# A change to a kernel

A Trainium2 kernel in raw Bass. Each change is traced through the code before it is run; then its result is given, and at the end why.

## The inputs

The reference program's inputs, by name, type and shape:

~~~text
x: float32 [3125, 256]
src: int32 [100000]
dst: int32 [100000]
edge_attr_3: float32 [100000, 3]
edge_attr_4: float32 [100000, 4]
edge_attr_8: float32 [100000, 8]
edge_weight: float32 [100000]
L0_gnn_W6: float32 [256, 256]
L0_gnn_b6: float32 [256]
L0_gnn_W7: float32 [256, 256]
L0_gnn_b7: float32 [256]
L0_gnn_Wp: float32 [256, 256]
L0_gnn_bp: float32 [256]
L1_gnn_w1_s: float32 [64, 64]
L1_gnn_w1_v: float32 [64, 64]
L1_gnn_wsc_s: float32 [64, 64]
L1_gnn_wsc_v: float32 [64, 64]
L1_gnn_w2_s: float32 [128, 64]
L1_gnn_w2_v: float32 [128, 64]
L1_gnn_fc_w1: float32 [8, 64]
L1_gnn_fc_w2: float32 [64, 64]
L1_gnn_fc_w3: float32 [64, 256]
L1_gnn_g_s: float32 [64]
L1_gnn_g_v: float32 [64]
L2_gnn_W: float32 [256, 256]
L2_gnn_a_src: float32 [8, 32]
L2_gnn_a_dst: float32 [8, 32]
L2_gnn_edge_W: float32 [256, 3]
L2_gnn_edge_b: float32 [256]
L2_gnn_bias: float32 [256]
L3_gnn_W: float32 [256, 256]
L3_gnn_b: float32 [256]
~~~

## The kernel

This version passes the check below. Parts that the changes do not touch are left out, as marked.

~~~python
from contextlib import ExitStack
import numpy as np
import concourse.bass as bass
from concourse import mybir
F32, I32, BF16 = mybir.dt.float32, mybir.dt.int32, mybir.dt.bfloat16
ALU, ACT, AX = mybir.AluOpType, mybir.ActivationFunctionType, mybir.AxisListType
def up(n, m):
    return -(-n // m) * m
P = 128
N, E, D = 3125, 100000, 256
NB = -(-N // P)
NPAD = NB * P
# ... lines 13 to 17 left out
H, HD = 8, 32
MUL = 64
NCD = up((E + (P - 1) * NB) // P, 8)
GS = 2
NUS = up((E + (GS * P - 1) * NB) // (GS * P), 16)
NCS = NUS * GS
RD, RS = 8, 16
D_IDX, D_DL, D_W, D_EA, D_ONE, D_DST = 0, 1, 2, 3, 6, 7
NO_DST = 4095.0
S_IDX, S_SL, S_SH, S_EA = 0, 1, 2, 6
TW = D + H
BIG = float(2.0 ** 100)
EPS0, EPS1 = 1e-12, 1e-5
class Signal:
    def __init__(self, sem):
        self.s, self.base = sem, 0
    def n(self, k):
        return self.base + k
    def over(self, k):
        self.base += k
class Slots:
# ... lines 39 to 42 left out
    def n(self, c, ring):
        return self.base[c % ring] + 16 * (c // ring + 1)
    def over(self, items, ring):
        for c in range(items):
            self.base[c % ring] += 16
# ... lines 48 to 55 left out
def program(nc, t, out):
    with ExitStack() as ctx:
# ... lines 58 to 63 left out
        def again(old, count):
            new = Signal(old.s)
            new.over(old.base + count)
# ... lines 67 to 73 left out
        ps = [ctx.enter_context(nc.psum_tensor(f"bank{i}", [P, 512], F32))[:, :] for i in range(8)]
        rec_d_dram, rec_s_dram = dram("rec_d", (P * NCD + PADS, RD)), dram("rec_s", (P * NCS + PADS, RS))
# ... lines 76 to 80 left out
        weights_dram = dram("weights_dram", (NCS, P, D))
        din_dram = dram("din_dram", (NB, P))
        ew_dram = dram("ew_dram", (4, D))
        JD, JS = up(NCD, P) // P, up(NUS, P) // P
        blk_d_dram, blk_s_dram = dram("blk_d_dram", (P, JD), I32), dram("blk_s_dram", (P, JS), I32)
        dl_dram, ea_dram = dram("dl_dram", (NCD, P), BF16), dram("ea_dram", (9, NCD, P), BF16)
        ident, iota = sb("ident", P), sb("iota", P)
        lane = sb("lane", 1)
        rec_d = sb("rec_d_sb", NCD * RD)
        big = sb("big", NCS * RS)
        acc = sb("acc", 2 * NCD * H)
        x = sb("x_res", NB * D)
        norm = sb("norm", max(NCD, NCS))
        idx_s, sl_s = sb("idx_s", NCS, I32), sb("sl_s", NCS)
# ... lines 95 to 97 left out
        ring = sb("ring", 6100)
# ... lines 99 to 101 left out
        recd3 = rec_d.rearrange("p (c r) -> p c r", r=RD)
        recd3i = rec_d.bitcast(I32).rearrange("p (c r) -> p c r", r=RD)
        def cut(buf, at, n, *dims):
            r = buf[:, at:at + n]
            if len(dims) == 2:
                r = r.rearrange("p (a b) -> p a b", a=dims[0])
            if len(dims) == 3:
                r = r.rearrange("p (a b c) -> p a b c", a=dims[0], b=dims[1])
            return r
# ... lines 111 to 122 left out
        def then_v(ins):
            ins.then_inc(v_step.s, 1)
            v_step.over(1)
            v.wait_ge(v_step.s, v_step.n(0))
        def then_a(ins):
            ins.then_inc(a_step.s, 1)
            a_step.over(1)
            a.wait_ge(a_step.s, a_step.n(0))
        met = signal("engines_met")
        def meet():
            for eng in (v, a, pe, g):
                eng.drain().then_inc(met.s, 1)
            for eng in (v, a, pe, g, sp):
                eng.wait_ge(met.s, met.n(4))
            met.over(4)
# ... lines 138 to 180 left out
        stage_s = acc[:, 0:EJ * RS].rearrange("p (j r) -> p j r", r=RS)
# ... lines 182 to 205 left out
        ones, before = small[:, 0:P], small[:, P:2 * P]
# ... lines 207 to 212 left out
        pad_s, pad_d = sl_s[:, 0:NCS], norm[:, 0:NCD]
# ... lines 214 to 219 left out
        def prepare_pool():
            g.iota(iota, [[1, P]], base=0, channel_multiplier=0,
                   allow_small_or_imprecise_dtypes=True).then_inc(made.s, 1)
            g.iota(lane, [[0, 1]], base=0, channel_multiplier=1,
# ... lines 224 to 228 left out
            g.memset(pad_d.rearrange("p (c r) -> p c r", r=RD)[:, :, D_DL], -1.0).then_inc(made.s, 1)
            g.memset(pad_d.rearrange("p (c r) -> p c r", r=RD)[:, :, D_DST], NO_DST).then_inc(made.s, 1)
            g.iota(number_s, [[1, JS]], base=0, channel_multiplier=JS,
                   allow_small_or_imprecise_dtypes=True).then_inc(number_made.s, 1)
            g.iota(number_d, [[1, JD]], base=0, channel_multiplier=JD,
# ... lines 234 to 257 left out
        def prepare_sync():
# ... lines 259 to 265 left out
            sp.dma_start(rec_s_dram[0:P * NCS].rearrange("(p n c) r -> p n (c r)", p=P, n=RS),
                         rows(pad_s, RS, NCS)).then_inc(prefilled.s, 16)
# ... lines 268 to 391 left out
        def count_vector(k, b):
# ... lines 393 to 395 left out
            v.tensor_tensor(cnt_lo[at_b % 2], rows(iota_p, BJ, P), lanes(key_lo[k][:, js], BJ, P), ALU.is_equal)
            v.tensor_tensor(cnt_hi[at_b % 2], rows(iota_p[:, 0:NB], BJ, NB), lanes(key_hi[k][:, js], BJ, NB),
                            ALU.is_equal).then_inc(counted_hot.s, 1)
        def start_vector(k, unit, ends):
# ... lines 400 to 403 left out
            v.drain().then_inc(totals.s, 1)
# ... lines 405 to 410 left out
            then_v(v.tensor_scalar(start, firsts, float(unit), None, ALU.mult))
            v.tensor_tensor(start, start, ps[0][:, 4 * NB:5 * NB], ALU.add).then_inc(start_ready.s, 1)
        def rank_vector(k, b):
# ... lines 414 to 416 left out
            v.tensor_tensor(hot_lo[at_b % 2], rows(iota_p, BJ, P), lanes(key_lo[k][:, js], BJ, P), ALU.is_equal)
            then_v(v.tensor_tensor(hot_hi[at_b % 2], rows(iota_p[:, 0:NB], BJ, NB), lanes(key_hi[k][:, js], BJ, NB),
                                   ALU.is_equal))
            v.tensor_tensor(hot_w[at_b % 2], hot_hi[at_b % 2].rearrange("p j (o k) -> p j o k", o=1)
                            .to_broadcast([P, BJ, 3, NB]),
                            w_part[:, :, js].rearrange("p s (j o) -> p j s o", o=1).to_broadcast([P, BJ, 3, NB]),
                            ALU.mult).then_inc(ranked_hot.s, 1)
            v.wait_ge(bcast_in.s(at_b, 2), bcast_in.n(at_b, 2))
            for q in range(BJ):
                at_q = (at_b % 2) * BJ + q
                ins = v.scalar_tensor_tensor(out=bcast[at_b % 2][:, q, :], in0=bcast[at_b % 2][:, q, :],
                                             scalar=key_f[k][:, b * BJ + q:b * BJ + q + 1], in1=lower_p,
                                             op0=ALU.is_equal, op1=ALU.mult, accum_out=earlier[:, at_q:at_q + 1])
            ins.then_inc(bcast_used.s, 1)
        def rows_vector(k, b, chunks):
# ... lines 432 to 434 left out
            then_v(v.tensor_tensor(picked_rows, hot_hi[at_b % 2],
                                   ps[4][:, 0:BJ * NB].rearrange("p (j k) -> p j k", j=BJ), ALU.mult))
# ... lines 437 to 444 left out
            if padded < BJ:
                n = BJ - padded
                then_v(v.tensor_scalar(place[:, 0:n], iota[:, 0:n], float(P * chunks + b * BJ + padded - EF), pad_lane,
                                       ALU.add, ALU.mult))
                then_v(v.tensor_tensor(place_hi[:, padded:BJ], place_hi[:, padded:BJ], place[:, 0:n], ALU.add))
            v.scalar_tensor_tensor(out=row_of[k][:, js], in0=place_lo, scalar=float(chunks), in1=place_hi,
                                   op0=ALU.mult, op1=ALU.add).then_inc(rows_ready.s, 1)
# ... lines 452 to 459 left out
        def prepare_vector():
# ... lines 461 to 463 left out
            v.drain().then_inc(consts.s, 1)
# ... lines 465 to 468 left out
            v.drain().then_inc(consts.s, 1)
            v.wait_ge(made.s, 2)
            v.tensor_scalar(ident, iota, lane[:, 0:1], None, ALU.is_equal)
            v.tensor_scalar(before, iota, lane[:, 0:1], None, ALU.is_gt)
            v.tensor_scalar(pad_lane, lane, float(P - 1), None, ALU.is_equal)
            v.tensor_scalar(ident_b, iota, lane[:, 0:1], None, ALU.is_equal)
            v.tensor_copy(iota_p, iota)
            then_v(v.tensor_scalar(lower_p, iota, lane[:, 0:1], None, ALU.is_lt))
# ... lines 477 to 482 left out
            field(stage_d[:, :, D_DL], dst_i, 0, P - 1)
# ... lines 484 to 486 left out
            v.drain().then_inc(fields_staged.s, 1)
# ... lines 488 to 502 left out
            start_vector(0, GS * P, ends_s)
            for b in range(NBATCH + 1):
# ... lines 505 to 507 left out
                if b >= 1:
                    rows_vector(0, b - 1, NCS)
# ... lines 510 to 524 left out
            v.drain().then_inc(deg_kept.s, 1)
        o = 0
        rec_b = cut(acc, o, 3 * P, 3, P)
        o += 3 * P
        rec_t = cut(acc, o, 2 * P, 2, P)
        o += 2 * P
        h1 = cut(acc, o, 2 * 512, 2, 512)
        o += 2 * 512
        h2 = cut(acc, o, 2 * 512, 2, 512)
        o += 2 * 512
        RW = 16
        w_out = cut(acc, o, RW * D, RW, D)
        o += RW * D
        fc1 = cut(acc, o, 512, 4, P)
        o += 512
        fc2, fc3 = acc[:, o:o + P], acc[:, o + P:o + P + D]
        o += P + D
        assert o <= DIN
        fc_all = acc[:, o - 512 - P - D:o]
        din_t, din_row = ring[0:NB, 5200:5200 + P], acc[:, DIN:DIN + NPAD]
# ... lines 545 to 552 left out
        NG = NCS // 8
        def mlp_vector():
# ... lines 555 to 557 left out
            then_v(v.tensor_scalar(fc3, fc3, 0.125, None, ALU.mult))
            v.tensor_scalar(fc3[:, 2 * MUL:3 * MUL], fc3[:, 2 * MUL:3 * MUL], 0.5773502691896258, None,
                            ALU.mult).then_inc(fc_scaled.s, 1)
# ... lines 561 to 591 left out
        def mlp_tensor():
            pe.wait_ge(deg_kept.s, 1)
            pe.wait_ge(fc_scaled.s, 1)
            for n in range(8 * NG + 14):
# ... lines 596 to 621 left out
                if 0 <= c < NCS:
# ... lines 623 to 633 left out
        def mlp_scalar():
            for n in range(8 * NG + 14):
# ... lines 636 to 658 left out
                if 0 <= c < NCS:
# ... lines 660 to 665 left out
                    a.mul(w_out[:, c % RW, 0:2 * MUL], ps[5 + c % 3][:, 0:2 * MUL],
# ... lines 667 to 689 left out
        def root_scalar(buf):
            a.wait_ge(var_ready.s, var_ready.n(1))
            a.activation(buf, buf, ACT.Sqrt).then_inc(root_ready.s, 1)
            var_ready.over(1)
        def reciprocal_of_root(buf):
            v.wait_ge(root_ready.s, root_ready.n(1))
            root_ready.over(1)
            then_v(v.reciprocal(buf, buf))
        def layernorm_vector():
# ... lines 699 to 706 left out
            for b in range(NB):
                ins = v.tensor_scalar(x3[:, b, :], x3[:, b, :], mv[:, b, 0:1], rstd[:, b:b + 1],
                                      ALU.subtract, ALU.mult)
            return ins
        def write_table(table, view):
            sp.wait_ge(table_ready.s, table_ready.n(1))
            sp.dma_start(table.rearrange("(b p) k -> p b k", p=P), view).then_inc(table_out.s, 16)
            table_ready.over(1)
            table_out.over(16)
        def load(buf, src):
            sp.dma_start(buf, src).then_inc(weights_in.s, 16)
            weights_in.over(16)
# ... lines 719 to 726 left out
                    ins.then_inc(col_turned.s, 1)
                b = n - 2
                if b >= 0:
                    pe.wait_ge(col_kept.s, col_kept.n(b + 1))
                    if b >= 4:
                        pe.wait_ge(col_ended.s, col_ended.n(b - 3))
                    for k in range(2):
                        ins = pe.matmul(ps[4 + b % 4][:, 0:width], turned[:, b % 4, k * P:(k + 1) * P], weight[:, k, :],
                                        start=(k == 0), stop=(k == 1))
                    ins.then_inc(col_product.s, 1)
        def linear_keep(b):
            a.wait_ge(col_turned.s, col_turned.n(b + 1))
            if b >= 4:
                a.wait_ge(col_product.s, col_product.n(b - 3))
            a.copy(turned[:, b % 4, :], ps[b % 4][:, 0:D]).then_inc(col_kept.s, 1)
        def linear_scalar():
            for b in range(NB):
                linear_keep(b)
        def linear_over():
            for s in (col_turned, col_kept, col_product, col_ended):
                s.over(NB)
        def relu_bias_vector(view, bias):
            for b in range(NB):
                v.wait_ge(col_product.s, col_product.n(b + 1))
                v.tensor_tensor(view[:, b, :], ps[4 + b % 4][:, 0:D], bias, ALU.add).then_inc(col_ended.s, 1)
                v.wait_ge(col_ended.s, col_ended.n(b + 1))
                ins = v.tensor_scalar(view[:, b, :], view[:, b, :], 0.0, None, ALU.max)
            return ins
        x_zeroed, x_in, rec_in = signal("x_zeroed"), signal("x_in"), signal("rec_in")
        hot_made, din_picked, normed = signal("hot_made"), signal("din_picked"), signal("normed")
        norm_squared, norm_rooted = signal("norm_squared"), signal("norm_rooted")
        weighed, summed, added = signal("weighed"), signal("summed"), signal("added")
        RG = 24
        spare = rows(iota.bitcast(BF16), 2, 2 * P)
        gathered = slots("gathered", RG)
        w6, w7, wp = (cut(wts, k * 512, 512, 2, D) for k in range(3))
        b6, b7, bp = (wts[:, 1536 + k * D:1536 + (k + 1) * D] for k in range(3))
# ... lines 764 to 770 stand in the diff
        NT = up(NCD, P) // P
        row_parts = [acc[:, NB * D + k * 3 * NT * P // 2:NB * D + (k + 1) * 3 * NT * P // 2].bitcast(BF16)
                     .rearrange("p (s e) -> p s e", s=3) for k in range(2)]
        row_left = ring[:, 5120:5120 + NT * P]
        rows_turned, rows_split = signal("rows_turned"), signal("rows_split")
        rows_out = [signal(f"rows_out{k}") for k in range(2)]
        row_fields = (D_EA, D_EA + 1, D_EA + 2, D_DL)
        def last_chunk(g_i):
            return min(g_i * P, NCD - P)
        def rows_tensor():
            pe.wait_ge(rec_in.s, 16)
            for f, where in enumerate(row_fields):
                for g_i in range(NT):
                    c0 = last_chunk(g_i)
                    ins = pe.transpose(ps[2 * f + g_i // 4][:, g_i % 4 * P:(g_i % 4 + 1) * P],
                                       recd3[:, c0:c0 + P, where], ident)
                ins.then_inc(rows_turned.s, 1)
        def rows_vector_parts():
            for f in range(4):
                v.wait_ge(rows_turned.s, f + 1)
                if f >= 2:
                    v.wait_ge(rows_out[f % 2].s, 16 * 6)
                part = row_parts[f % 2]
                halves = ((0, 4 * P, ps[2 * f]), (4 * P, NT * P, ps[2 * f + 1]))
                for lo, hi, bank in halves:
                    ins = v.tensor_copy(part[:, 0, lo:hi], bank[:, 0:hi - lo])
                then_v(ins)
                if f < 3:
                    for lo, hi, bank in halves:
                        ins = v.tensor_tensor(row_left[:, lo:hi], bank[:, 0:hi - lo], part[:, 0, lo:hi], ALU.subtract)
                    then_v(ins)
                    then_v(v.tensor_copy(part[:, 1, :], row_left))
                    then_v(v.tensor_tensor(row_left, row_left, part[:, 1, :], ALU.subtract))
                    then_v(v.tensor_copy(part[:, 2, :], row_left))
                v.drain().then_inc(rows_split.s, 1)
        def rows_sync():
            tail = NCD - (NT - 1) * P
            for f in range(4):
                sp.wait_ge(rows_split.s, f + 1)
                for s in range(3 if f < 3 else 1):
                    table = ea_dram[3 * s + f] if f < 3 else dl_dram
                    part = row_parts[f % 2][:, s, :]
                    sp.dma_start(table[0:(NT - 1) * P].rearrange("(g c) e -> c g e", c=P),
                                 part[:, 0:(NT - 1) * P].rearrange("c (g e) -> c g e", e=P)).then_inc(rows_out[f % 2].s, 16)
                    sp.dma_start(table[(NT - 1) * P:NCD], part[P - tail:P, (NT - 1) * P:NT * P]
                                 ).then_inc(rows_out[f % 2].s, 16)
        def first_sync():
            load(w6, two("L0_gnn_W6"))
            load(w7, two("L0_gnn_W7"))
            load(wp, two("L0_gnn_Wp"))
            load(b6, everywhere("L0_gnn_b6", D))
            load(b7, everywhere("L0_gnn_b7", D))
            load(bp, everywhere("L0_gnn_bp", D))
            sp.dma_start(rec_d, by_rank(rec_d_dram)).then_inc(rec_in.s, 16)
            sp.wait_ge(x_zeroed.s, 1)
            sp.dma_start(x3[:, 0:NB - 1, :],
                         t["x"][0:(NB - 1) * P, :].rearrange("(b p) k -> p b k", p=P)).then_inc(x_in.s, 16)
            sp.dma_start(x3[0:LAST, NB - 1, :], t["x"][(NB - 1) * P:N, :]).then_inc(x_in.s, 16)
            write_table(x_table, staged)
            rows_sync()
        def first_pool():
# ... lines 832 to 839 stand in the diff
                ).then_inc(gathered.s(c, RG), 16)
        def first_vector():
            v.memset(x, 0.0).then_inc(x_zeroed.s, 1)
            v.wait_ge(x_in.s, 32)
            v.memset(staged[:, :, D:TW], 0.0)
            then_v(v.tensor_copy(staged[:, :, 0:D], x3))
            v.tensor_copy(staged[:, :, D], deg_s[:, 0:NB]).then_inc(table_ready.s, 1)
            then_v(v.memset(acc0, 0.0))
            v.wait_ge(rec_in.s, 16)
            rows_vector_parts()
            v.wait_ge(din_in.s, 16)
            blk1, blk2 = Numbers(v, regs_v, blk_d_row, NB - 1), Numbers(v, regs_v2, blk_d_row, NB - 1)
            for n in range(NCD + 16):
                c = n - 2
# ... lines 854 to 860 stand in the diff
                if 0 <= c < NCD:
                    i = c // 8
                    if c % 8 == 0:
                        v.wait_ge(hot_made.s, hot_made.n(i + 1))
                        if i >= 1:
                            v.wait_ge(din_picked.s, din_picked.n(i))
                    ins = v.tensor_tensor(picked[:, c % 8, :], dst_hot[i % 3][:, c % 8, :],
                                          acc[:, bass.ds(blk2.at(c) * P + DIN, P)], ALU.mult)
                    if c % 8 == 7:
                        then_v(ins)
                        v.tensor_reduce(din_e, picked, AX.X, ALU.add).then_inc(din_picked.s, 1)
                        v.wait_ge(din_picked.s, din_picked.n(i + 1))
                        for k in range(8 * i, 8 * i + 8):
                            v.wait_ge(gathered.s(k, RG), gathered.n(k, RG))
                        r0, at8 = (8 * i) % RG, root[:, 8 * (i % 2):8 * (i % 2) + 8]
                        then_v(v.tensor_tensor(at8, xg[:, r0:r0 + 8, D], din_e, ALU.mult))
                        v.tensor_scalar(at8, at8, EPS0, None, ALU.add).then_inc(norm_squared.s, 1)
                c = n - 4
                if 0 <= c < NCD and c % 8 == 7:
                    i = c // 8
                    at8 = root[:, 8 * (i % 2):8 * (i % 2) + 8]
                    v.wait_ge(norm_rooted.s, norm_rooted.n(i + 1))
                    then_v(v.reciprocal(at8, at8))
                    v.tensor_tensor(norm[:, 8 * i:8 * i + 8], at8, recd3[:, 8 * i:8 * i + 8, D_W],
# ... lines 885 to 895 stand in the diff
                if 0 <= c < NCD and c % 8 == 7:
                    i = c // 8
                    at8 = root[:, 8 * (i % 2):8 * (i % 2) + 8]
                    a.wait_ge(norm_squared.s, norm_squared.n(i + 1))
# ... lines 900 to 910 stand in the diff
        def first_tensor():
# ... lines 912 to 923 stand in the diff
        first_vector()
# ... lines 925 to 932 stand in the diff
        def h6_vector():
            v.wait_ge(weights_in.s, weights_in.n(0))
            relu_bias_vector(h6, b6).then_inc(table_ready.s, 1)
        pe.wait_ge(weights_in.s, weights_in.n(0))
        linear_tensor(acc0, w6)
        linear_scalar()
        h6_vector()
# ... lines 940 to 980 stand in the diff
        wsc = wts[0:MUL, 128:128 + 2 * MUL]
        w2 = wts[:, 256:256 + 2 * MUL]
        gain_s, gain_v = wts[:, 384:384 + MUL], wts[:, 448:448 + MUL]
        def second_sync():
            sp.wait_ge(table_out.s, table_out.n(0))
            sp.dma_start(big[:, 0:NCS * RS], by_rank(rec_s_dram)).then_inc(rec_in.s, 16)
            load(w1[:, 0:MUL], t["L1_gnn_w1_s"])
            load(w1[:, MUL:2 * MUL], t["L1_gnn_w1_v"])
            load(wsc[:, 0:MUL], t["L1_gnn_wsc_s"])
            load(wsc[:, MUL:2 * MUL], t["L1_gnn_wsc_v"])
            load(w2[:, 0:MUL], t["L1_gnn_w2_s"])
            load(w2[:, MUL:2 * MUL], t["L1_gnn_w2_v"])
            load(gain_s, everywhere("L1_gnn_g_s", MUL))
            load(gain_v, everywhere("L1_gnn_g_v", MUL))
        second_sync()
        gather_pool(hg, h6_table, lambda c: recd3i[:, c, D_IDX:D_IDX + 1], NCD, R2)
# ... lines 997 to 1005 stand in the diff
        linear_scalar()
        then_v(relu_bias_vector(h7, b7))
        linear_over()
        meet()
        def residual_vector():
            for b in range(NB):
                v.wait_ge(col_product.s, col_product.n(b + 1))
                v.tensor_tensor(x3[:, b, :], x3[:, b, :], ps[4 + b % 4][:, 0:D], ALU.add).then_inc(col_ended.s, 1)
                v.wait_ge(col_ended.s, col_ended.n(b + 1))
                ins = v.tensor_tensor(x3[:, b, :], x3[:, b, :], bp, ALU.add)
            then_v(ins)
        linear_tensor(h7, wp)
        linear_scalar()
        residual_vector()
        linear_over()
        layernorm_vector()
        root_scalar(rstd)
        meet()
        acc1 = cut(acc, 0, NB * 512, NB, 512)
        turned1 = cut(ring, 0, 1024, 2, 512)
        neg_sl = norm[:, 0:NCS]
        keys_kept = signal("keys_kept")
        def vector_parts(bank, b):
            for q in range(4):
                part = x3[:, b, 0:MUL] if q == 0 else x3[:, b, MUL + q - 1:4 * MUL:3]
                ins = pe.transpose(bank[0:MUL, q * P:(q + 1) * P], part, ident)
            return ins
        def parts_product(bank, at0, cols, weights):
            for q in range(4):
                w = weights[:, 0:MUL] if q == 0 else weights[:, MUL:2 * MUL]
                ins = pe.matmul(bank[:, at0 + q * MUL:at0 + (q + 1) * MUL], cols[0:MUL, q * P:(q + 1) * P], w,
                                start=True, stop=True)
            return ins
        def y_sync():
            write_table(y_table, acc1[:, :, 0:D])
        def y_tensor():
# ... lines 1042 to 1059 left out
        def y_vector():
            v.wait_ge(rec_in.s, 32)
            v.tensor_copy(idx_s, recs3.bitcast(I32)[:, :, S_IDX])
            then_v(v.tensor_copy(sl_s, recs3[:, :, S_SL]))
            v.tensor_scalar(neg_sl, sl_s, -1.0, None, ALU.mult).then_inc(keys_kept.s, 1)
            for b in range(NB):
                v.wait_ge(col_product.s, col_product.n(b + 1))
                ins = v.tensor_scalar(acc1[:, b, 0:D], ps[2 + b % 2][:, 0:D], 0.125, None, ALU.mult)
                ins.then_inc(col_ended.s, 1)
            v.wait_ge(col_ended.s, col_ended.n(NB))
            v.drain().then_inc(table_ready.s, 1)
# ... lines 1071 to 1098 left out
        def third_sync():
# ... lines 1100 to 1106 left out
            for c in range(NCS):
# ... lines 1108 to 1110 left out
        def vector_part(eng, c):
            m = mid[:, c % 2, :]
            vec = m[:, 0:3 * P].rearrange("p (d s u) -> p d s u", d=3, s=2)
            return eng.tensor_tensor(vec[:, :, 0, :], rows(m[:, 512:576], 3, MUL),
                                     lanes(recs3[:, c, S_SH + 1:S_SH + 4], 3, MUL), ALU.mult)
        def third_pool():
            for n in range(NCS + 6):
                if n < NCS:
# ... lines 1119 to 1125 left out
                if c >= 0 and c % 2:
                    g.wait_ge(dotted.s, c + 1)
                    if c >= 2:
                        g.wait_ge(summed.s, summed.n(c - 1))
                    vector_part(g, c).then_inc(mids_g.s, 1)
        def third_scalar():
            a.wait_ge(keys_kept.s, 1)
            for n in range(NCS + 7):
                c = n - 7
                if c >= 0:
# ... lines 1136 to 1139 left out
                    for d in range(3):
                        ins = a.mul(dots[:, c % 2, d * MUL:(d + 1) * MUL], y[:, (1 + d) * MUL:(2 + d) * MUL],
# ... lines 1142 to 1144 left out
                if 0 <= c < NCS:
                    i, hot = c // 4, oh1[c // 4 % 2]
                    if c % 4 == 0 and i >= 2:
                        a.wait_ge(summed.s, summed.n(4 * i - 4))
                    ins = a.activation(hot[:, c % 4, :], iota, ACT.Abs, bias=neg_sl[:, c:c + 1])
                    if c % 4 == 3:
                        then_a(ins)
                        a.activation(hot, hot, ACT.Relu, bias=1.0, scale=-1.0).then_inc(hot_made.s, 1)
        def third_vector():
            then_v(v.memset(acc, 0.0))
            blk = Numbers(v, regs_v, blk_s_row, NB - 1)
            for n in range(NCS + 3):
                c = n
                if c < NCS:
# ... lines 1159 to 1164 left out
                    if c >= 2:
                        v.wait_ge(summed.s, summed.n(c - 1))
                    v.tensor_tensor(vec[:, :, 1, :], rows(w[:, MUL:2 * MUL], 3, MUL),
                                    slot[:, 2 * MUL:].rearrange("p (d u) -> p d u", d=3), ALU.mult)
                    v.wait_ge(reduced.s, c + 1)
                    v.tensor_tensor(m[:, 448:576], w[:, 2 * MUL:4 * MUL], slot[:, 0:2 * MUL],
                                    ALU.mult).then_inc(dotted.s, 1)
                    v.tensor_tensor(m[:, 384:448], w[:, 0:MUL], slot[:, MUL:2 * MUL],
                                    ALU.mult).then_inc(mixed.s, 1)
# ... lines 1174 to 1177 left out
                if c >= 0 and c % GS == GS - 1:
                    u = c // GS
                    v.wait_ge(summed.s, summed.n(c + 1))
                    if u >= 1:
                        v.wait_ge(added.s, added.n(u))
                    here = acc[:, bass.ds(blk.at(u) * 512, 512)]
                    v.tensor_tensor(here, here, ps[6 + u % 2], ALU.add).then_inc(added.s, 1)
        def third_tensor():
            for c in range(NCS):
                u = c // GS
# ... lines 1188 to 1192 left out
                pe.wait_ge(hot_made.s, hot_made.n(c // 4 + 1))
                if c % GS == 0 and u >= 2:
                    pe.wait_ge(added.s, added.n(u - 1))
                pe.matmul(ps[6 + u % 2], oh1[c // 4 % 2][:, c % 4, :], mid[:, c % 2, 0:512],
                          start=(c % GS == 0), stop=(c % GS == GS - 1)).then_inc(summed.s, 1)
        hot_made.over(NCD // 8)
# ... lines 1199 to 1203 left out
        gathered.over(NCS, RY)
        w_rows_in.over(NCS, W1)
        summed.over(NCS)
        added.over(NUS)
        hot_made.over(NCS // 4)
# ... lines 1209 to 1252 left out
        def output_vector():
            v.tensor_scalar(dn, deg_s[:, NB:2 * NB], 1.0, None, ALU.max).then_inc(var_ready.s, 1)
            reciprocal_of_root(dn)
            then_v(v.tensor_scalar(dn, dn, float(1.0 / np.sqrt(2.0 * MUL)), None, ALU.mult))
            for b in range(NB):
                v.wait_ge(col_product.s, col_product.n(b + 1))
                then_v(v.tensor_scalar(o1[:, b, :], ps[2 + b % 2][:, 0:D], dn[:, b:b + 1], None, ALU.mult))
                v.scalar_tensor_tensor(out=o1[:, b, :], in0=ps[2 + b % 2][:, D:2 * D], scalar=0.125,
                                       in1=o1[:, b, :], op0=ALU.mult, op1=ALU.add).then_inc(col_ended.s, 1)
            v.wait_ge(squared.s, 2 * NB)
            then_v(v.tensor_scalar(ss[:, 0, :], ss[:, 0, :], 1.0 / MUL, EPS1, ALU.mult, ALU.add))
            v.tensor_scalar(ss[:, 1, :], ss[:, 1, :], 1.0 / (3 * MUL), EPS1, ALU.mult,
                            ALU.add).then_inc(var_ready.s, 1)
            reciprocal_of_root(small[:, 50:50 + 2 * NB])
            for b in range(NB):
                ov = o1[:, b, MUL:D].rearrange("p (d u) -> p d u", d=3)
                xv = x3[:, b, MUL:D].rearrange("p (u d) -> p d u", d=3)
                v.scalar_tensor_tensor(out=o1[:, b, 0:MUL], in0=o1[:, b, 0:MUL], scalar=ss[:, 0, b:b + 1],
                                       in1=gain_s, op0=ALU.mult, op1=ALU.mult)
                then_v(v.scalar_tensor_tensor(out=ov, in0=ov, scalar=ss[:, 1, b:b + 1], in1=rows(gain_v, 3, MUL),
                                              op0=ALU.mult, op1=ALU.mult))
# ... lines 1274 to 1285 left out
        alpha, amax = cut(acc, 0, NCD * H, NCD, H), cut(acc, NCD * H, NCD * H, NCD, H)
        source = cut(acc, 0, NB * TW, NB, TW)
# ... lines 1288 to 1303 left out
        first_bc, last_bc = acc[:, 8000:8000 + NCD], acc[:, 9000:9000 + NCD]
        flag0, flag1 = ring[:, 4400:4400 + P], ring[:, 4528:4528 + P]
        dst = recd3[:, :, D_DST]
        off_first, off_last = recd3[:, :, D_W], recd3[:, :, D_EA]
        turn_in, turn_f, turn_b = (recd3[0:H, :, D_EA + k] for k in (1, 2, 3))
        CH = NCD // 2
        fwd, bwd = norm[0:H, 0:NCD], small[0:H, 0:NCD]
# ... lines 1311 to 1315 left out
        def attention_sync():
            sp.wait_ge(ew_out.s, 32)
            sp.wait_ge(rows_out[0].s, 16 * 12)
            sp.wait_ge(rows_out[1].s, 16 * 8)
# ... lines 1320 to 1344 left out
        def attention_scalar():
# ... lines 1346 to 1353 left out
            a.drain().then_inc(table_ready.s, 1)
# ... lines 1355 to 1358 left out
        def attention_vector():
            v.memset(wq[0:96, :], 0.0).then_inc(wexp_zeroed.s, 1)
            then_v(v.memset(amat, 0.0))
            v.tensor_scalar(first_lane, lane, 0.0, None, ALU.is_equal)
            then_v(v.tensor_scalar(last_lane, lane, float(P - 1), None, ALU.is_equal))
            v.tensor_scalar(flag0, lanes(first_lane, 1, P)[:, 0, :], 1.0, None, ALU.mult)
            v.tensor_scalar(flag1, lanes(last_lane, 1, P)[:, 0, :], 1.0, None, ALU.mult)
            v.drain().then_inc(ends_flags.s, 1)
# ... lines 1367 to 1373 left out
            v.drain().then_inc(amat_made.s, 1)
# ... lines 1375 to 1379 left out
            v.drain().then_inc(att_kept.s, 1)
# ... lines 1381 to 1400 left out
        def attention_constants_vector():
# ... lines 1402 to 1404 left out
            v.drain()
            for edges in ea_t:
                ins = v.tensor_scalar(edges, edges, ones_row, None, ALU.add)
            v.drain().then_inc(edges_cleared.s, 1)
            v.wait_ge(ends_kept.s, ends_kept.n(4))
            for away, ends in ((off_first, first_bc), (off_last, last_bc)):
                then_v(v.tensor_tensor(away, dst, ends, ALU.not_equal))
                v.tensor_scalar(away, away, -BIG, None, ALU.mult)
# ... lines 1413 to 1419 left out
            for turn in (turn_in, turn_f, turn_b):
                v.tensor_scalar(turn, turn, -BIG, None, ALU.mult)
            v.tensor_scalar(step, iota, -1.0, lane[:, 0:1], ALU.add, ALU.is_equal)
            then_v(v.tensor_scalar(h_of, iota, lane[:, 0:1], None, ALU.is_equal))
# ... lines 1424 to 1426 left out
            then_v(v.tensor_scalar(step, step, BIG, None, ALU.mult))
            v.drain().then_inc(consts_made.s, 1)
# ... lines 1429 to 1452 left out
        hots_made, heads_done, enc_done = again(mixed, NCS), again(dotted, NCS), again(reduced, NCS)
        made_heads, added_logits, reduced_heads = again(scaled_y, NCS), again(mids_v, NUS), again(mids_g, NUS)
        logits_kept, logits_turned, turns_made = again(rec_turned, NG), again(rec_kept, NG), again(first_done, NG)
        turns_kept, maxed, max_turned = again(first_act, NG), again(second_done, NG), again(second_act, NG)
        picked_ends, max_kept = again(third_done, NCS), again(w_kept, NCS)
        nodes_spread, enc_kept = again(rows_ready, 2 * NBATCH), again(hot_made, 0)
# ... lines 1459 to 1545 left out
        def logits_scalar():
            a.wait_ge(consts_made.s, consts_made.n(1))
            for n in range(NCD + 16):
# ... lines 1549 to 1554 left out
                for i in range(NBT):
# ... lines 1556 to 1568 left out
                    if n == end + 11:
# ... lines 1570 to 1572 left out
                        a.mul(picks[0:parts, 0, :], cmask[0:parts, :], both[0:parts, i % 2, 0:1])
                        a.mul(picks[0:parts, 1, :], cmask[0:parts, :], both[0:parts, i % 2, P - 1:P]
# ... lines 1575 to 1581 left out
        def logits_vector():
            def columns(i):
                v.wait_ge(hot_in.s(i, 3), hot_in.n(i, 3))
                rows_i = hot_n[:, i % 3, 0:in_batch(i) * P]
                v.tensor_scalar(rows_i, rows_i, lane, None, ALU.is_equal).then_inc(hots_made.s, 1)
# ... lines 1587 to 1589 left out
            for n in range(NCD + 16):
                c = n
                if c < NCD:
# ... lines 1593 to 1599 left out
                    v.tensor_tensor(prod2[:, c % 2, :], hd[:, 0:D], enc[:, c % 3, :], ALU.mult
# ... lines 1601 to 1611 left out
                for i in range(NBT):
                    end = min(16 * i + 15, NCD - 1)
                    parts = in_batch(i) * H
                    if n == end + 2:
                        here = alpha[:, 16 * i:end + 1, :]
# ... lines 1617 to 1619 left out
                        then_v(v.tensor_tensor(here, here, reds[:, r0:r0 + parts // H, :], ALU.add))
                        v.scalar_tensor_tensor(out=here, in0=here, scalar=0.2, in1=here, op0=ALU.mult,
# ... lines 1622 to 1640 left out
        gathered.over(NCD, R3)
        hot_made.over(NCD)
        spill.over(NCD, R3)
# ... lines 1644 to 1665 left out
        def weighted_rows(eng, c):
            eng.wait_ge(exps.s, exps.n(c // 4 + 1))
            eng.wait_ge(spill.s(c, RB), spill.n(c, RB))
            if c >= 8:
                eng.wait_ge(summed.s, summed.n(c - 7))
            return eng.tensor_tensor(msg[:, c % 8, 0:D].rearrange("p (h d) -> p h d", h=H),
                                     hs[:, c % RB, :].rearrange("p (h d) -> p h d", h=H),
                                     lanes(msg[:, c % 8, D:TW], H, HD), ALU.mult)
        def sums_pool():
            g.memset(hsrc, 0.0).then_inc(accs_zeroed.s, 1)
        def sums_scalar():
            for n in range(NCD + 6):
                if n < NCD and n % 4 == 0:
                    i, hot = n // 4, oh3[n // 4 % OH3]
                    if i >= OH3:
                        a.wait_ge(summed.s, summed.n(4 * (i - OH3) + 4))
                    for k in range(4):
                        ins = a.activation(hot[:, k, :], iota, ACT.Abs, bias=recd3[:, n + k, D_DL:D_DL + 1], scale=-1.0)
                    then_a(ins)
                    a.activation(hot, hot, ACT.Relu, bias=1.0, scale=-1.0).then_inc(hot_made.s, 1)
                c = n - 6
                if c >= 0 and c % 4 == 3:
                    i = c // 4
                    a.wait_ge(lowered.s, lowered.n(1 if 4 * i + 4 <= CH else 2))
                    if i >= 2:
                        a.wait_ge(summed.s, summed.n(4 * i - 4))
                    a.activation(msg[:, 4 * (i % 2):4 * (i % 2) + 4, D:TW], alpha[:, 4 * i:4 * i + 4, :],
                                 ACT.Exp).then_inc(exps.s, 1)
        def sums_tensor():
# ... lines 1695 to 1707 left out
            for c in range(NCD):
                pe.wait_ge(hot_made.s, hot_made.n(c // 4 + 1))
                pe.wait_ge(msgs_v.s, msgs_v.n(c + 1))
                if c >= 8:
                    pe.wait_ge(added.s, added.n(c - 7))
                pe.matmul(ps[c % 8][:, 0:TW], oh3[c // 4 % OH3][:, c % 4, :], msg[:, c % 8, :],
                          start=True, stop=True).then_inc(summed.s, 1)
        def carry_vector():
# ... lines 1716 to 1721 left out
            v.drain().then_inc(carried.s, 1)
# ... lines 1723 to 1735 left out
        def sums_vector():
            blk = Numbers(v, regs_v, blk_d_row, NB - 1)
            v.wait_ge(accs_zeroed.s, accs_zeroed.n(1))
            for n in range(NCD + 4):
                c = n
                if c < NCD:
                    weighted_rows(v, c).then_inc(msgs_v.s, 1)
                c = n - 4
                if c >= 0:
                    v.wait_ge(summed.s, summed.n(c + 1))
                    if c >= 1:
                        v.wait_ge(added.s, added.n(c))
                    here = big[:, bass.ds(blk.at(c) * TW, TW)]
                    v.tensor_tensor(here, here, ps[c % 8][:, 0:TW], ALU.add).then_inc(added.s, 1)
            v.wait_ge(added.s, added.n(NCD))
        sums_sync()
        sums_pool()
        sums_scalar()
        sums_tensor()
        carry_vector()
        sums_vector()
        summed.over(NCD)
        added.over(NCD)
        meet()
        den = ring[:, 0:NB * H].rearrange("p (b h) -> p b h", h=H)
        def attention_end_vector():
            then_v(v.tensor_scalar(den, hsrc[:, :, D:TW], 1e-10, None, ALU.max))
            then_v(v.reciprocal(den, den))
            for b in range(NB):
                o2 = hsrc[:, b, 0:D]
                v.tensor_tensor(o2.rearrange("p (h d) -> p h d", h=H), o2.rearrange("p (h d) -> p h d", h=H),
                                lanes(den[:, b, :], H, HD), ALU.mult)
                then_v(v.tensor_tensor(x3[:, b, :], x3[:, b, :], bias, ALU.add))
                ins = v.tensor_tensor(x3[:, b, :], x3[:, b, :], o2, ALU.add)
            then_v(ins)
            layernorm_vector()
        attention_end_vector()
        root_scalar(rstd)
        meet()
# ... lines 1775 to 1783 stand in the diff
            reciprocal_of_root(dinv)
            v.wait_ge(weights_in.s, weights_in.n(0))
            for b in range(NB):
                v.wait_ge(col_product.s, col_product.n(b + 1))
                v.tensor_tensor(scaled[:, b, :], ps[4 + b % 4][:, 0:D], b3, ALU.add).then_inc(col_ended.s, 1)
                v.wait_ge(col_ended.s, col_ended.n(b + 1))
                ins = v.tensor_scalar(scaled[:, b, :], scaled[:, b, :], dinv[:, b:b + 1], None, ALU.mult)
            ins.then_inc(table_ready.s, 1)
# ... lines 1792 to 1823 stand in the diff
                                             in1=x3[:, b, :], op0=ALU.mult, op1=ALU.add)
            then_v(ins)
            layernorm_vector()
            v.drain().then_inc(table_ready.s, 1)
        def end_sync():
            sp.wait_ge(table_ready.s, table_ready.n(1))
            sp.dma_start(out[0:(NB - 1) * P, :].rearrange("(b p) k -> p b k", p=P),
                         x3[:, 0:NB - 1, :]).then_inc(stored.s, 16)
            sp.dma_start(out[(NB - 1) * P:N, :], x3[0:LAST, NB - 1, :]).then_inc(stored.s, 16)
            sp.wait_ge(stored.s, 32)
        hot_made.over(NCD // 4)
        load(w3, two("L3_gnn_W"))
        load(b3, everywhere("L3_gnn_b", D))
        pe.wait_ge(weights_in.s, weights_in.n(0))
        linear_tensor(x3, w3)
        root_scalar(dinv)
        linear_scalar()
        scaled_vector()
        linear_over()
        write_table(scaled_table, scaled)
        v.wait_ge(table_out.s, table_out.n(0))
        meet()
        gather_pool(sg, scaled_table, lambda c: idx_s[:, c:c + 1], NCS, R4)
        fourth_vector()
        fourth_tensor()
        end_vector()
        root_scalar(rstd)
        end_sync()
        for eng in (v, a, pe, g):
            eng.wait_ge(stored.s, 32)
class Marks(dict):
    pass
_INS = ['x', 'src', 'dst', 'edge_attr_3', 'edge_attr_4', 'edge_attr_8', 'edge_weight', 'L0_gnn_W6', 'L0_gnn_b6',
        'L0_gnn_W7', 'L0_gnn_b7', 'L0_gnn_Wp', 'L0_gnn_bp', 'L1_gnn_w1_s', 'L1_gnn_w1_v', 'L1_gnn_wsc_s',
        'L1_gnn_wsc_v', 'L1_gnn_w2_s', 'L1_gnn_w2_v', 'L1_gnn_fc_w1', 'L1_gnn_fc_w2', 'L1_gnn_fc_w3', 'L1_gnn_g_s',
        'L1_gnn_g_v', 'L2_gnn_W', 'L2_gnn_a_src', 'L2_gnn_a_dst', 'L2_gnn_edge_W', 'L2_gnn_edge_b', 'L2_gnn_bias',
# ... lines 1860 to 1873 left out
~~~

## The check

Each version is built for the chip and then run in the instruction-level simulator with its race detector on. The run must end, and the outputs must be finite and agree with the reference within bounds. A version can fail by a data race, a semaphore race, a deadlock, NaN or inf, wrong values, a read of memory that it has not written, or a refusal by the build. The simulator fills memory that was never written with NaN and refuses most reads of bytes that still belong to an earlier tile.

## Change 1, to the kernel above

~~~diff
--- before.py
+++ after.py
@@ -764,7 +764,7 @@
         staged = cut(big, 0, NB * TW, NB, TW)
         acc0 = cut(acc, 0, NB * D, NB, D)
         xg = cut(big, NB * TW, RG * TW, RG, TW)
-        onehot = cut(ring, 0, 1024, 8, P)
+        fours = [cut(ring, o, 4 * P, 4, P) for o in (0, 4 * P, 5120)]
         dst_hot = [cut(ring, 1024 * (1 + k), 1024, 8, P) for k in range(3)]
         picked = cut(ring, 4096, 8 * P, 8, P)
         din_e, root = small[:, 0:8], small[:, 16:32]
@@ -832,8 +832,8 @@
             g.wait_ge(table_out.s, table_out.n(0))
             g.wait_ge(rec_in.s, 16)
             for c in range(NCD):
-                if c >= RG:
-                    g.wait_ge(summed.s, summed.n(c - RG + 1))
+                if c >= RG and c % 4 == 0:
+                    g.wait_ge(summed.s, summed.n((c - RG) // 4 + 1))
                 g.indirect_dma_start(
                     out=xg[:, c % RG, :], out_offset=None, in_=x_table,
                     in_offset=bass.IndirectOffsetOnAxis(ap=recd3i[:, c, D_IDX:D_IDX + 1], axis=0)
@@ -854,7 +854,7 @@
                 if 0 <= c < NCD and c % 8 == 0:
                     i = c // 8
                     if i >= 3:
-                        v.wait_ge(weighed.s, weighed.n(8 * i - 16))
+                        v.wait_ge(weighed.s, weighed.n(2 * i - 4))
                     v.tensor_tensor(dst_hot[i % 3], rows(iota, 8, P), lanes(recd3[:, 8 * i:8 * i + 8, D_DL], 8, P),
                                     ALU.is_equal).then_inc(hot_made.s, 1)
                 c = n - 3
@@ -885,11 +885,12 @@
                                     ALU.mult).then_inc(normed.s, 1)
                 c = n - 16
                 if c >= 0:
-                    v.wait_ge(summed.s, summed.n(c + 1))
+                    if c % 4 == 0:
+                        v.wait_ge(summed.s, summed.n(c // 4 + 1))
                     if c >= 1:
                         v.wait_ge(added.s, added.n(c))
                     here = acc[:, bass.ds(blk1.at(c) * D, D)]
-                    v.tensor_tensor(here, here, ps[c % 7][:, 0:D], ALU.add).then_inc(added.s, 1)
+                    v.tensor_tensor(here, here, half_bank(c), ALU.add).then_inc(added.s, 1)
         def first_scalar():
             for n in range(NCD + 12):
                 c = n - 3
@@ -900,11 +901,15 @@
                     a.activation(at8, at8, ACT.Sqrt).then_inc(norm_rooted.s, 1)
                 c = n - 12
                 if c >= 0:
+                    m = c // 4
                     a.wait_ge(normed.s, normed.n(c // 8 + 1))
-                    if c >= 8:
-                        a.wait_ge(summed.s, summed.n(c - 7))
-                    a.mul(onehot[:, c % 8, :], dst_hot[c // 8 % 3][:, c % 8, :],
-                          norm[:, c:c + 1]).then_inc(weighed.s, 1)
+                    if m >= 3 and c % 4 == 0:
+                        a.wait_ge(summed.s, summed.n(m - 2))
+                    ins = a.mul(fours[m % 3][:, c % 4, :], dst_hot[c // 8 % 3][:, c % 8, :], norm[:, c:c + 1])
+                    if c % 4 == 3:
+                        ins.then_inc(weighed.s, 1)
+        def half_bank(c):
+            return ps[c // 4 % 3 * 2 + c % 4 // 2][:, c % 2 * D:c % 2 * D + D]
         def spare_product():
             pe.matmul(ps[7].rearrange("p (o k) -> p o k", o=2), iota[:, 0:P // 2].bitcast(BF16), spare,
                       start=True, stop=True)
@@ -912,12 +917,15 @@
             rows_tensor()
             pe.wait_ge(rows_split.s, 4)
             for c in range(NCD):
+                m = c // 4
                 pe.wait_ge(gathered.s(c, RG), gathered.n(c, RG))
-                pe.wait_ge(weighed.s, weighed.n(c + 1))
-                if c >= 7:
-                    pe.wait_ge(added.s, added.n(c - 6))
-                pe.matmul(ps[c % 7][:, 0:D], onehot[:, c % 8, :], xg[:, c % RG, 0:D],
-                          start=True, stop=True).then_inc(summed.s, 1)
+                if c % 4 == 0:
+                    pe.wait_ge(weighed.s, weighed.n(m + 1))
+                    if m >= 3:
+                        pe.wait_ge(added.s, added.n(4 * (m - 2)))
+                ins = pe.matmul(half_bank(c), fours[m % 3][:, c % 4, :], xg[:, c % RG, 0:D], start=True, stop=True)
+                if c % 4 == 3:
+                    ins.then_inc(summed.s, 1)
                 spare_product()
         first_sync()
         first_pool()
@@ -925,8 +933,8 @@
         first_scalar()
         first_tensor()
         gathered.over(NCD, RG)
-        weighed.over(NCD)
-        summed.over(NCD)
+        weighed.over(NCD // 4)
+        summed.over(NCD // 4)
         added.over(NCD)
         meet()
         h6 = cut(big, 0, NB * D, NB, D)
@@ -940,41 +948,49 @@
         linear_over()
         write_table(h6_table, h6)
         meet()
-        R2 = 12
+        R2 = 20
         hg = cut(ring, 0, R2 * D, R2, D)
-        hot4 = cut(ring, R2 * D, 512, 4, P)
+        hot16 = cut(acc, NB * D, 16 * P, 16, P)
         def gather_pool(slot, table, index, count, ring_len):
             g.wait_ge(table_out.s, table_out.n(0))
             for c in range(count):
-                if c >= ring_len:
-                    g.wait_ge(summed.s, summed.n(c - ring_len + 1))
+                if c >= ring_len and c % 4 == 0:
+                    g.wait_ge(summed.s, summed.n((c - ring_len) // 4 + 1))
                 g.indirect_dma_start(
                     out=slot[:, c % ring_len, :], out_offset=None, in_=table,
                     in_offset=bass.IndirectOffsetOnAxis(ap=index(c), axis=0)).then_inc(gathered.s(c, ring_len), 16)
         def second_vector():
             then_v(v.memset(acc0, 0.0))
             blk = Numbers(v, regs_v, blk_d_row, NB - 1)
-            for n in range(NCD + 2):
+            for n in range(NCD + 8):
                 if n < NCD:
-                    if n >= 4:
-                        v.wait_ge(summed.s, summed.n(n - 3))
-                    v.tensor_scalar(hot4[:, n % 4, :], iota, recd3[:, n, D_DL:D_DL + 1], norm[:, n:n + 1],
-                                    ALU.is_equal, ALU.mult).then_inc(weighed.s, 1)
-                c = n - 2
+                    if n >= 16 and n % 4 == 0:
+                        v.wait_ge(summed.s, summed.n(n // 4 - 3))
+                    ins = v.tensor_scalar(hot16[:, n % 16, :], iota, recd3[:, n, D_DL:D_DL + 1], norm[:, n:n + 1],
+                                          ALU.is_equal, ALU.mult)
+                    if n % 4 == 3:
+                        ins.then_inc(weighed.s, 1)
+                c = n - 8
                 if c >= 0:
-                    v.wait_ge(summed.s, summed.n(c + 1))
+                    if c % 4 == 0:
+                        v.wait_ge(summed.s, summed.n(c // 4 + 1))
                     if c >= 1:
-                        v.wait_ge(added.s, added.n(c))
+                        v.drain()
                     here = acc[:, bass.ds(blk.at(c) * D, D)]
-                    v.tensor_tensor(here, here, ps[c % 7][:, 0:D], ALU.add).then_inc(added.s, 1)
+                    ins = v.tensor_tensor(here, here, half_bank(c), ALU.add)
+                    if c % 4 == 3:
+                        ins.then_inc(added.s, 1)
         def second_tensor():
             for c in range(NCD):
+                m = c // 4
                 pe.wait_ge(gathered.s(c, R2), gathered.n(c, R2))
-                pe.wait_ge(weighed.s, weighed.n(c + 1))
-                if c >= 7:
-                    pe.wait_ge(added.s, added.n(c - 6))
-                pe.matmul(ps[c % 7][:, 0:D], hot4[:, c % 4, :], hg[:, c % R2, :],
-                          start=True, stop=True).then_inc(summed.s, 1)
+                if c % 4 == 0:
+                    pe.wait_ge(weighed.s, weighed.n(m + 1))
+                    if m >= 3:
+                        pe.wait_ge(added.s, added.n(m - 2))
+                ins = pe.matmul(half_bank(c), hot16[:, c % 16, :], hg[:, c % R2, :], start=True, stop=True)
+                if c % 4 == 3:
+                    ins.then_inc(summed.s, 1)
                 spare_product()
         recs3 = cut(big, 0, NCS * RS, NCS, RS)
         w1 = wts[0:MUL, 0:2 * MUL]
@@ -997,9 +1013,9 @@
         second_vector()
         second_tensor()
         gathered.over(NCD, R2)
-        weighed.over(NCD)
-        summed.over(NCD)
-        added.over(NCD)
+        weighed.over(NCD // 4)
+        summed.over(NCD // 4)
+        added.over(NCD // 4)
         meet()
         h7 = acc0
         linear_tensor(acc0, w7)
@@ -1775,9 +1791,9 @@
         w3, b3 = cut(wts, 0, 512, 2, D), wts[:, 512:512 + D]
         dinv = small[:, 0:NB]
         scaled = cut(big, 0, NB * D, NB, D)
-        R4 = 12
+        R4 = 20
         sg = cut(ring, 0, R4 * D, R4, D)
-        oh4 = cut(ring, R4 * D, 4 * P, 4, P)
+        oh16 = cut(acc, NB * D, 16 * P, 16, P)
         stored = signal("stored")
         def scaled_vector():
             v.tensor_scalar(dinv, deg_d[:, NB:2 * NB], 1.0, None, ALU.add).then_inc(var_ready.s, 1)
@@ -1792,32 +1808,39 @@
             then_v(v.memset(acc0, 0.0))
         def fourth_vector():
             blk = Numbers(v, regs_v, blk_s_row, NB - 1)
-            for n in range(NCS + 3):
+            for n in range(NCS + 8):
                 if n < NCS:
-                    if n >= 4:
-                        v.wait_ge(summed.s, summed.n(n - 3))
-                    v.tensor_scalar(oh4[:, n % 4, :], iota, sl_s[:, n:n + 1], None, ALU.is_equal
-                                    ).then_inc(hot_made.s, 1)
-                c = n - 3
+                    if n >= 16 and n % 4 == 0:
+                        v.wait_ge(summed.s, summed.n(n // 4 - 3))
+                    ins = v.tensor_scalar(oh16[:, n % 16, :], iota, sl_s[:, n:n + 1], None, ALU.is_equal)
+                    if n % 4 == 3:
+                        ins.then_inc(hot_made.s, 1)
+                c = n - 8
                 if c >= 0 and c % GS == GS - 1:
-                    u = c // GS
-                    v.wait_ge(summed.s, summed.n(c + 1))
+                    m, u = c // 4, c // GS
+                    if u % 2 == 0:
+                        v.wait_ge(summed.s, summed.n(m + 1))
                     if u >= 1:
-                        v.wait_ge(added.s, added.n(u))
+                        v.drain()
                     here = acc[:, bass.ds(blk.at(u) * D, D)]
-                    v.tensor_tensor(here, here, ps[3 + u % 4][:, 0:D], ALU.add).then_inc(added.s, 1)
+                    ins = v.tensor_tensor(here, here, ps[m % 7][:, u % 2 * D:u % 2 * D + D], ALU.add)
+                    if u % 2 == 1:
+                        ins.then_inc(added.s, 1)
         def fourth_tensor():
             for c in range(NCS):
-                u = c // GS
-                pe.wait_ge(hot_made.s, hot_made.n(c + 1))
+                m, u = c // 4, c // GS
                 pe.wait_ge(gathered.s(c, R4), gathered.n(c, R4))
-                if c % GS == 0 and u >= 4:
-                    pe.wait_ge(added.s, added.n(u - 3))
-                pe.matmul(ps[3 + u % 4][:, 0:D], oh4[:, c % 4, :], sg[:, c % R4, :],
-                          start=(c % GS == 0), stop=(c % GS == GS - 1)).then_inc(summed.s, 1)
+                if c % 4 == 0:
+                    pe.wait_ge(hot_made.s, hot_made.n(m + 1))
+                    if m >= 7:
+                        pe.wait_ge(added.s, added.n(m - 6))
+                ins = pe.matmul(ps[m % 7][:, u % 2 * D:u % 2 * D + D], oh16[:, c % 16, :], sg[:, c % R4, :],
+                                start=(c % GS == 0), stop=(c % GS == GS - 1))
+                if c % 4 == 3:
+                    ins.then_inc(summed.s, 1)
                 spare_product()
         def end_vector():
-            v.wait_ge(added.s, added.n(NUS))
+            v.wait_ge(added.s, added.n(NUS // 2))
             for b in range(NB):
                 then_v(v.tensor_tensor(acc0[:, b, :], acc0[:, b, :], scaled[:, b, :], ALU.add))
                 ins = v.scalar_tensor_tensor(out=x3[:, b, :], in0=acc0[:, b, :], scalar=dinv[:, b:b + 1],
~~~

### Trace

1. Hunks in order.
- `onehot` becomes `fours`: three 4×P tiles at ring 0, 512 and 5120.
- `first_pool` waits on `summed` once per four chunks.
- The `dst_hot` wait becomes `weighed.n(2 * i - 4)`.
- The layer-1 add reads `half_bank(c)`.
- `first_scalar` and `first_tensor` signal per group of four, on banks 0–5.
- The `over` counts of `weighed` and `summed` are quartered.
- Layer 2: `R2` 20; `hot4` in ring becomes `hot16` in `acc` from NB*D; `gather_pool` waits per four; lag 8; `v.drain()` replaces the `added` wait.
- Layer 4: `R4` 20, `oh16` in `acc`, banks `m % 7` in halves, end wait `NUS // 2`.

2. Constants: NB = 25, NCD = 808 (202 fours, 101 eights), NUS = 416, NCS = 832 (208 fours). `acc` has 2·808·8 = 12928 words. NT = 7.

3. `fours` space. Words 0–1024 were `onehot`. `dst_hot` is 1024–4096 and `picked` 4096–5120. Word 5120 begins `row_left` (5120–6016). Could scalar write `fours[2]` while vector still uses `row_left`? Scalar first waits `normed.n(1)`, which vector raises after `rows_vector_parts`. Ordered. The end, 5632, is inside 6100.

4. Layer-1 rings.
- `fours`: m = 3 waits `summed.n(1)`, so group 0 is finished; the last, m = 201, waits n(199), group 198. Exact.
- `dst_hot`: i = 3 waits `weighed.n(2)`, chunks 0–7, the previous tenant; i = 100 waits n(196), chunks to 783 = 8·97+7. Exact.
- `xg`: c = 24 waits `summed.n(1)`, chunks 0–3; c = 25–27 follow on the same queue. The vector's read of column D precedes `normed`, hence `weighed` and `summed`, so it is covered.

5. Layer-1 banks. Group m uses banks 2(m%3) and 2(m%3)+1. m = 3 waits `added.n(4)`, so group 0 has been read; m = 201 waits n(796), groups to 198. Vector reads only after all four matmuls of a group. Does `start=True` for the second half of a bank harm the first? The Trainium skill's PSUM page says that it clears written bits, not data, and neither half accumulates. Closed. Bank 7 is only `spare_product`.

6. Layer-1 deadlock. Vector at n = 16 waits for group 0, which needs `normed` 1, raised at n = 11. Group 1 is needed at n = 20 and uses the same `normed`. At n = 8i+11 vector waits for the root, which scalar issues at its n = 8i+10, after chunks to 8i−3; those need at most `summed` 2i−3, group 2i−4, which needs `added` 8(i−3), long done. The gather for chunk 8i+7 needs groups to 2i−5. No cycle. The last trip c = 807 closes group 201, matching `NCD // 4`.

7. Layer-2 counts. hot16: n = 16 waits `summed.n(1)`, chunks 0–3; n = 804 waits n(198), chunks to 791, its previous slots 788–791. Add at n = 8 needs group 0, whose `weighed` came at n = 3. PE m = 3 waits `added.n(1)`. Increments: 202 each, matching the `over` lines. `hg` ends at 5120. `v.drain()` stands between successive adds, so a repeated block sees the earlier sum.

8. Who else holds `acc` words 6400–8448, where `hot16` now lies? `row_parts` starts at `NB * D + k * 3 * NT * P // 2`: part 0 is 6400–7744, part 1 is 7744–9088. They are sources of DMAs issued by `rows_sync`: `sp.dma_start(table[...], part[...]).then_inc(rows_out[f % 2].s, 16)`. f = 0 and 2 read part 0 (12 DMAs in all); f = 1 and 3 read part 1 (8).

9. Which waits cover those reads? Vector waits `rows_out[f % 2]` ≥ 96 at f = 2 and 3, covering only f = 0 and f = 1. The reads of f = 2 (six DMAs over 6400–7744) and f = 3 (two, over 7744–8192) are waited for by `sp.wait_ge(rows_out[0].s, 16 * 12)` and `16 * 8` in `attention_sync`, two layers later. Does anything between order them before `hot16`?
- `meet()` drains v, a, pe and g; sp only waits, and no completion of the f = 2 or f = 3 DMAs enters it.
- `weights_in` in layer 1 counts loads issued before `rows_sync`; so do `rec_in`, `x_in` and the x-table's `table_out`.
- The h6 `table_out` DMA is issued later on sp, but its waiters are g in `gather_pool` and sp in `second_sync`, both after the `meet()`. The Trainium skill's DMA page also states that completion is not FIFO per issuing engine.

10. Vector's path in `second_vector`: memset `acc0` (0–6400, disjoint), then n = 0 writes `hot16[:, 0, :]`, words 6400–6528, with no wait, since `summed` is waited only from n = 16. So n = 0–15 write all of 6400–8448 while nothing has established that the f = 2 and f = 3 DMAs have finished reading. In time they probably have, being issued before 808 chunks of layer 1, but no semaphore says so.

11. Does the passing code already do this? `y_vector` writes `acc1` rows from b = 13 (6656) onward, after waiting `rec_in` 32, whose second increment is a DMA issued on sp after all row DMAs. A checker that treats one queue as ordered is satisfied there; part of that stage (`y_tensor`) is also left out and could contain a wait. The new write precedes any such wait by vector, so neither explanation covers it. Old `hot4` lay in ring, away from these reads.

12. Layer 4. `oh16` reuses the same words, but after `attention_sync` has waited for all of `rows_out`. Banks: m = 7 waits `added.n(1)`; the halves of a bank accumulate one after the other, u even ending before u odd starts. Vector at n = 4m+9 waits for group m, with hots made to 4m+9. 208 increments meet `NUS // 2`. Closed.

13. Weighing: the counts, banks and rings all close. The one fault met is in layer 2: vector writes of `hot16` over `row_parts` words with the f = 2 and f = 3 DMA reads unwaited. The values would most likely be right, so the forecast is an unordered access reported by the race detector; the remaining chance of a pass lies in the detector judging by actual time.

Verdict before the run: it fails with a data race (chance of passing: 27 in 100).

### Result

The version failed with a data race.

~~~text
RaceCondition: Single-core race (core 0)
WRITE(acc) without proper synchronization with prior op READ(acc) that updates rows_out0 to 112, but this WRITE only waited on rows_out0 >= 96. The prior op is SDMA packets on HWDGE queue of SP (qSPDynamicHW) engines 0,1,2,3,4,5,6,7,8,9,10,11,12,13,14,15 (#400 on engine 0).
Prior Instruction I-26518 :  SP DMACopy wait:S[rows_split]>=3 out=[dt.bfloat16@ea_dram_set+206848:[[128, 128], [16384, 6], [1, 128]]] in=[dt.bfloat16@acc_set+12800:[[25856, 128], [128, 6], [1, 128]]] queue=qSPDynamicHW mode=Copy oob_is_err=True cce_op=AluOpType.bypass single_packet=False ant_dge_precooked=True  update:S[rows_out0]+=16
Current Instruction I-56563 : DVE TensorScalarPtr wait:S[vector_step]>=1136 out=[dt.float32@acc_set+6400:[[12928, 128], [1, 128]]] in=[dt.float32@iota_set:[[128, 128], [1, 128]], dt.float32@rec_d_sb_set+1:[[6464, 128], [1, 1]], dt.float32@norm_set:[[832, 128], [1, 1]]] op0=AluOpType.is_equal reverse0=False op1=AluOpType.mult reverse1=False apply_transpose=False is_tensor_scalar_addr=False is_scalar_tensor_tensor=False is_tensor_tensor_scan=False negate_second_output=False 
~~~

## Trying a fix

Steps 8 to 10 found this fault. The message's READ starts at bfloat16 element 12800, word 6400: the first DMA of f = 2, which raises `rows_out0` from 96 to 112. The DVE write is `hot16` tile 0. Vector needs the final counts, 192 and 128.

~~~diff
--- before.py
+++ after.py
@@ -961,4 +961,6 @@
                     in_offset=bass.IndirectOffsetOnAxis(ap=index(c), axis=0)).then_inc(gathered.s(c, ring_len), 16)
         def second_vector():
+            v.wait_ge(rows_out[0].s, 16 * 12)
+            v.wait_ge(rows_out[1].s, 16 * 8)
             then_v(v.memset(acc0, 0.0))
             blk = Numbers(v, regs_v, blk_d_row, NB - 1)
~~~

Six DMAs each for f = 0 and f = 2 give 192; six for f = 1 and two for f = 3 give 128. Vector therefore writes `hot16` only after every `row_parts` read has ended. Sync issues these DMAs after `rows_split`, raised in layer 1, so no cycle forms. `oh16` follows the waits in `attention_sync`. The remaining risk is a later fault, in layer 2 or 4, that this race hid. Chance of passing: 85 in 100.

The patched version passed the check.

The run confirms that vector's two waits remove the reported race and that no later fault shows; it does not test the wait for 128 alone, and the patched version was not run on a chip. The try says that vector needs both final counts, but only 192 is needed: the tiles over the words of f = 3, n = 10–13, come after the `summed` wait at n = 8, which already follows those reads (see the hindsight). This is a cure: both waits precede the first `hot16` write. Standing before `v.memset(acc0, 0.0)`, they also hold that memset, which writes other words, and so give up its possible overlap with the row DMAs. No printed place still needs the same repair.

## Why change 1 failed

The Trainium skill's DMA page makes the full completion count the proof that a DMA has landed; the same count proves that its reads have ended, and a new writer of its source needs that proof or another order after those reads. The write of `hot16` tile 0 has neither. Before the change, `hot4` in `ring` kept layer 2's one-hot tiles off these words. On a chip the order is equally missing. With all of layer 1 in between, corruption is improbable (not run).

The trace in hindsight. The trace's forecast was right: step 8 found the overlap, and steps 9 and 10 decided it.

Two clauses of step 10 are false. First, `summed` is not waited only from n = 16, since vector also waits on it at n = 8 and n = 12 before its adds, as step 7 says in part. Only the writes of n = 0–8 (words 6400–7552) precede any such wait. The n = 0 write stands.

Second, it is false that nothing orders the later tiles. The wait at n = 8 follows g's wait on `table_out`, by way of the gathers and their matmuls. The h6-table DMA that raises `table_out` is issued on SP after the row DMAs and, with 128 partitions outermost, runs on all 16 engines. Within one ring a later packet's write, here the semaphore increment, comes after an earlier packet's read. So by n = 9 the reads of f = 2 and f = 3 have ended, and only the reads of f = 2 race, against the writes of n = 0–8. Step 9 follows this path only as far as g, and step 13 repeats the claim for f = 3.

Step 5's "Bank 7 is only `spare_product`" holds for the chunk loop alone: `rows_tensor` turns part of f = 3 into bank 7 before it, and the wait for `rows_split` 4 keeps the two apart. Step 11 rests partly on left-out lines (`y_tensor`) and on a guess about one queue. That order is real within one ring for an earlier read and a later write, but not for an access after an earlier write, the strongly ordered semaphore increment apart.

The result settles step 13's doubt: the detector judged this pair by semaphore waits, not by when the DMA probably ended.

To carry over. When a change moves a buffer onto words that served as a DMA's source, find an order from that DMA's reads to the new writer. For a compute engine and a DMA issued on SP, as here, this is a wait, its own or one passed on by another engine, for that DMA's full completion count or for that of a later DMA in every ring that it used. A wait on another engine that nothing passes on before the write, or a drain-based meeting of engines none of which has waited so, does not cover such a DMA issued on SP.
